# A change to a kernel

A Trainium2 kernel in raw Bass. Each change is traced through the code before it is run; then its result is given, and at the end why.

## The inputs

From the reference program:

~~~python
kernel_name = 'mk_sandwich_d2_jaxref_r8_11ab31'
~~~

The reference program's inputs, by name, type and shape:

~~~text
L0_attn_resid: float32 [1, 1024, 512]
L0_attn_Wq: float32 [512, 512]
L0_attn_Wk: float32 [512, 128]
L0_attn_Wv: float32 [512, 128]
L0_attn_Wo: float32 [512, 512]
L0_ffn_qweight_gu: uint32 [64, 2752]
L0_ffn_qzeros_gu: uint32 [4, 344]
L0_ffn_scales_gu: float32 [4, 2752]
L0_ffn_g_idx_gu: int32 [512]
L0_ffn_qweight_down: uint32 [172, 512]
L0_ffn_qzeros_down: uint32 [10, 64]
L0_ffn_scales_down: float32 [10, 512]
L0_ffn_g_idx_down: int32 [1376]
L1_attn_w_q: float32 [512, 4096]
L1_attn_w_k: float32 [512, 1024]
L1_attn_w_v: float32 [512, 1024]
L1_attn_w_o: float32 [4096, 512]
L1_ffn_W_base: float32 [512, 512]
L1_ffn_b_base: float32 [512]
L1_ffn_W_router: float32 [8, 512]
L1_ffn_lora_A: float32 [8, 16, 512]
L1_ffn_lora_B: float32 [8, 512, 16]
~~~

## The kernel

This version passes the check below. Parts that the changes do not touch are left out, as marked.

~~~python
from contextlib import ExitStack, contextmanager
import concourse.bass as bass
import concourse.mybir as mybir
F32 = mybir.dt.float32
F32R = mybir.dt.float32r
I32 = mybir.dt.int32
U32 = mybir.dt.uint32
ALU = mybir.AluOpType
ACT = mybir.ActivationFunctionType
AX = mybir.AxisListType
P = 128
T = 1024
D = 512
KT = D // P
TB = T // P
HALF = 512
EPS = 1e-5
MASKED = 1e30
HEADS = 32
KV = 8
GH = HEADS // KV
# ... lines 22 to 32 left out
class Core:
    def __init__(self, nc, ctx):
        self.nc, self.own = nc, []
        self.banks = [ctx.enter_context(nc.psum_tensor(f"bank{i}", [P, HALF], F32)) for i in range(4)]
        self.slots = [ctx.enter_context(nc.psum_tensor(f"slot{i}", [P, 2 * HALF], F32)) for i in range(2)]
    def sem(self, name):
        handle = self.nc.alloc_semaphore(name=name)
        self.own.append(handle)
        return handle
    @contextmanager
    def stage(self, name):
        before, self.own = self.own, []
        with ExitStack() as ctx:
            yield lambda n, shape, dt=F32: ctx.enter_context(self.nc.sbuf_tensor(f"{name}_{n}", shape, dt))
# ... lines 47 to 49 left out
def constants(core, tensors, ident_d, mask_d):
    nc = core.nc
    ident, mask, eps, ones = tensors
    loaded = core.sem("const_loaded")
    set_ = core.sem("const_set")
    with nc.Block() as block:
        @block.sync
        def _(sp):
            sp.dma_start(ident[:, :], ident_d).then_inc(loaded, 16)
            sp.dma_start(mask[:, :], mask_d).then_inc(loaded, 16)
            sp.wait_ge(loaded, 32)
        @block.vector
        def _(dve):
# ... lines 63 to 65 left out
def seam(core, name, consts, acc, xh, xl, x_src, x_dst, residual, last):
    nc = core.nc
    ident, mask, eps, ones = consts
    src = x_src.rearrange("(b p) d -> p b d", p=P)
    dst = x_dst.rearrange("(b p) d -> p b d", p=P) if x_dst is not None else None
    with core.stage(name) as sb:
# ... lines 72 to 88 left out
        with nc.Block() as block:
            @block.sync
            def _(sp):
# ... lines 92 to 98 left out
            @block.scalar
            def _(act):
# ... lines 101 to 105 left out
                if not last:
                    for n in range(2 * KT):
                        act.wait_ge(turned, n + 1)
                        k, h = n % KT, n // KT
                        act.activation(xh[:, k, h * HALF:(h + 1) * HALF], core.banks[n % 4][:, :],
                                       ACT.Copy).then_inc(hi_ready, 1)
            @block.vector
            def _(dve):
                count = [0]
                def statistics(i, h, ready):
# ... lines 116 to 119 left out
                    for n, b in enumerate(blocks):
# ... lines 121 to 129 left out
                if residual:
                    for h in range(2):
# ... lines 132 to 134 left out
                        for b in range(h * hb, (h + 1) * hb):
                            dve.tensor_scalar(acc[:, b, :], acc[:, b, :], mv[0][:, b, 0:1], rstd[0][:, b:b + 1],
                                              ALU.subtract, ALU.mult).then_inc(scaled, 1)
# ... lines 138 to 146 left out
                for h in range(2):
# ... lines 148 to 150 left out
                    for b in range(h * hb, (h + 1) * hb):
                        dve.tensor_scalar(xn[:, b, :], acc[:, b, :], mv[1][:, b, 0:1], rstd[1][:, b:b + 1],
                                          ALU.subtract, ALU.mult).then_inc(xn_ready, 1)
                for n in range(2 * KT):
# ... lines 155 to 157 left out
                    dve.tensor_tensor(xl[:, k, cols], core.banks[n % 4][:, :], xh[:, k, cols].bitcast(F32),
                                      ALU.subtract).then_inc(lo_ready, 1)
            @block.tensor
            def _(pe):
                if last:
                    return
                for n in range(2 * KT):
# ... lines 165 to 167 left out
                    for b in range(hb):
                        pe.wait_ge(xn_ready, h * hb + b + 1)
                        t = pe.transpose(core.banks[n % 4][:, b * P:(b + 1) * P], xn[:, h * hb + b, k * P:(k + 1) * P],
                                         ident[:, :])
                    t.then_inc(turned, 1)
def products(pe, out, pairs, start=True, stop=True):
    for n, (w, m) in enumerate(pairs):
        mm = pe.matmul(out, w, m, start=start and n == 0, stop=stop and n == len(pairs) - 1)
    return mm
def three(wh, wl, mh, ml):
    return [(wh, mh), (wh, ml), (wl, mh)]
def project_layer0(core, consts, xh, xl, wq_d, wk_d, wv_d, cos_d, sin_d, q_scr, k_scr, v0, v0l):
# ... lines 180 to 183 left out
    with core.stage("p0") as sb:
# ... lines 185 to 206 left out
        with nc.Block() as block:
            @block.sync
            def _(sp):
# ... lines 210 to 222 left out
            @block.scalar
            def _(act):
                act.wait_ge(w_loaded, 48)
                act.activation(wh[:, :, 0:SW], raw[:, :, :], ACT.Copy).then_inc(w_hi, 1)
                for n in range(CH):
# ... lines 228 to 230 left out
                    act.activation(rh[:, n % 2, :], rot[:, n % 2, :], ACT.Copy,
                                   scale=(-DH0 ** -0.5 if n // 2 < QK - 1 else 1.0)).then_inc(rh_ready, 1)
                act.wait_ge(v_proj, 1)
                for b in range(2):
                    act.activation(v0[:, 4 * b:4 * b + 4, :], core.banks[b][:, :].rearrange("p (b n) -> p b n", n=P),
                                   ACT.Copy).then_inc(v_hi, 1)
            @block.gpsimd
            def _(pool):
# ... lines 239 to 244 left out
            @block.vector
            def _(dve):
                dve.wait_ge(w_hi, 1)
                dve.tensor_tensor(wl[:, :, 0:SW], raw[:, :, :], wh[:, :, 0:SW].bitcast(F32),
                                  ALU.subtract).then_inc(w_split, 1)
                dve.wait_ge(tables, 32)
                for n in range(CH):
# ... lines 252 to 263 left out
                    dve.scalar_tensor_tensor(rl[:, n % 2, :], rot[:, n % 2, :], scale, rh[:, n % 2, :].bitcast(F32),
                                             ALU.mult, ALU.subtract).then_inc(rl_ready, 1)
                for b in range(2):
                    dve.wait_ge(v_hi, b + 1)
                    dve.tensor_tensor(v0l[:, 4 * b:4 * b + 4, :], core.banks[b][:, :].rearrange("p (b n) -> p b n", n=P),
                                      v0[:, 4 * b:4 * b + 4, :].bitcast(F32), ALU.subtract).then_inc(v_lo, 1)
            @block.tensor
            def _(pe):
                pe.wait_ge(w_split, 1)
                for b in range(TB):
                    toks = slice(b * P, (b + 1) * P)
                    vc = slice(D + P, SW)
                    pairs = [pr for k in range(KT)
                             for pr in three(xh[:, k, toks], xl[:, k, toks], wh[:, k, vc], wl[:, k, vc])]
                    mm = products(pe, core.banks[b // 4][:, (b % 4) * P:(b % 4 + 1) * P], pairs)
                mm.then_inc(v_proj, 1)
                pe.wait_ge(w_swap, 8)
                for n in range(CH):
                    m, h = n // 2, n % 2
                    cols = slice(h * HALF, (h + 1) * HALF)
                    if n >= 2:
                        pe.wait_ge(prod, 2 * (n - 1))
                    for s, base in ((0, 0), (1, SW)):
                        wc = slice(base + m * P, base + (m + 1) * P)
                        pairs = [pr for k in range(KT)
                                 for pr in three(wh[:, k, wc], wl[:, k, wc], xh[:, k, cols], xl[:, k, cols])]
                        mm = products(pe, core.slots[n % 2][:, s * HALF:(s + 1) * HALF], pairs)
                    mm.then_inc(proj, 1)
def attention(core, name, layer, consts, acc, xh, xl, io):
    nc = core.nc
    ident, mask, eps, ones = consts
    one = layer == 1
    UNITS = 2 * GH
# ... lines 297 to 332 stand in the diff
        return range(2, UNITS + 2 if has_next else UNITS)
    def tail(has_next):
        return [] if has_next else ([] if one else [("R", 1)]) + [("W", 4 + c) for c in range(4)]
    def schedule(has_next):
        return [it for u in units_of(has_next) for tile in steps(u, has_next) for it in tile] + tail(has_next)
    start = [("K", 0), ("VT", 0), ("VT", 1), ("Q", 0), ("V", GH), ("Q", 1)] if one else []
    start += [("S", u, b) for u in range(AHEAD) for b in (3, 2, 1, 0)]
    first = list(start)
    start += [it for u in range(2) for tile in steps(u, True) for it in tile]
    N0, N = len(start), len(schedule(True))
    assert N % 2 == 0
    place_start = {it: n - N0 for n, it in enumerate(start)}
    place_turn = {it: n for n, it in enumerate(schedule(True))}
    place_last = {it: n for n, it in enumerate(schedule(False))}
    HI0 = sum(it[0] in ("K", "Q", "V") for it in start)
    with core.stage(name) as sb:
        probs = [sb(f"probs{i}", [P, 18 * P]) for i in range(NB)]
        pt_h = sb("pt_h", [P, 4, HALF], F32R)
        pt_l = sb("pt_l", [P, 4, HALF], F32R)
# ... lines 352 to 354 left out
        AJ = 2 if one else 1
# ... lines 356 to 360 left out
        if one:
            qh, ql = sb("qh", [P, 2, T], F32R), sb("ql", [P, 2, T], F32R)
            kh, kl = sb("kh", [P, T], F32R), sb("kl", [P, T], F32R)
            vh, vl = sb("vh", [P, TB, P], F32R), sb("vl", [P, TB, P], F32R)
# ... lines 365 to 368 left out
        else:
            DQ = 4 * DH0
            q_stack = sb("q_stack", [DQ, GH, T], F32R)
            k_stack = sb("k_stack", [DQ, KV, T], F32R)
            v_pad = sb("v_pad", [P, TB, GH, P], F32R)
            spread = sb("spread", [P, TB, 2, GH, DH0])
# ... lines 375 to 378 left out
            SPREADS = 3 * GH
        tbank, obank = core.banks[0:2], core.banks[2:4]
        kv_loaded = core.sem(f"{name}_kv_loaded")
        q_loaded = [core.sem(f"{name}_q_loaded{i}") for i in range(2 if one else GH)]
# ... lines 383 to 394 left out
        pt_hi = core.sem(f"{name}_pt_hi")
        pt_lo = core.sem(f"{name}_pt_lo")
        pv_done = core.sem(f"{name}_pv_done")
# ... lines 398 to 402 left out
        OUTS = UNITS if one else 2
        HIS = 2 + GH
        W_FIRST = [("kv", 0), ("q", 0), ("q", 1), ("q", 2)]
        W_TURN = [("q", 3), ("wo", 0), ("wo", 1), ("kv", 1), ("q", GH), ("q", GH + 1), ("wo", 2), ("wo", 3), ("q", GH + 2)]
        W_LAST = [w for w in W_TURN if w[0] == "wo" or w[0] == "q" and w[1] < GH]
        NW = len(W_TURN)
        full = lambda g, n: (g + 1) * N + (N0 + n + 1)
        read = lambda g, n: g * N + (N0 + n + 1 + 2)
        vacant = lambda g, n: g * N + (N0 + n + 1)
        slot_of = lambda n: core.slots[(N0 + n) % 2]
        full_before = lambda g, it, first: g * N + max(N0 + place_turn[it] + 1, N + N0 + place_start[first] + 1)
        q_used = lambda g, j: (full(g, place_turn[("Q", j - 2)]) if ("Q", j - 2) in place_turn
                               else full_before(g, ("Q", j + 2), ("Q", j - 2)))
        read_before = lambda g, it, first: g * N + max(N0 + place_turn[it] + 3 - N, N0 + place_start[first] + 3)
# ... lines 417 to 423 stand in the diff
            return t[:, j, :].rearrange("p (a c) -> p a c", a=4)[:, 0:4:3, :]
        def bank_view(t, s):
            return t[:, s, :] if s else t[:, s, :].rearrange("p (a c) -> p a c", a=2)
        def bank_out(u):
            return obank[u % 2][:, :] if u % 2 else obank[u % 2][:, :].rearrange("p (a c) -> p a c", a=2)
        def turns(eng, turn):
            with eng.Fori(0, KV - 1) as g:
                turn(g, place_turn, True)
            turn(KV - 1, place_last, False)
        with nc.Block() as block:
            @block.sync
            def _(sp):
                def load_q(g, j):
                    for rows in range(4):
                        sp.dma_start(q_stack[rows * DH0:(rows + 1) * DH0, j, :].bitcast(F32),
                                     io["q"][rows % 2][bass.ds(g * (GH * DH0) + j * DH0, DH0), :]).then_inc(q_loaded[j], 16)
                def load(g, what, j):
                    if what == "kv":
                        sp.wait_ge(kv_split, g + (j + 1))
                        for s, w in enumerate((io["wk"], io["wv"])):
                            sp.dma_start(wkv_raw[:, :, s * P:(s + 1) * P],
                                         w.rearrange("(k p) n -> p k n", p=P)[:, :, bass.ds(g * P + j * P, P)]).then_inc(kv_loaded, 16)
                    elif what == "q":
                        sp.wait_ge(q_split, g * GH + (j + 1))
                        sp.dma_start(wq_raw[:, j % 2, :, :], io["wq"].rearrange("(k p) n -> p k n", p=P)
                                     [:, :, bass.ds(g * (GH * P) + j * P, P)]).then_inc(q_loaded[j % 2], 16)
                    else:
                        sp.wait_ge(wo_split, g * GH + (j + 1))
                        sp.dma_start(wo_raw[:, j % 2, :],
                                     io["wo"][bass.ds(g * (GH * P) + j * P, P), :]).then_inc(wo_loaded[j % 2], 16)
                def turn(g, place, has_next):
# ... lines 455 to 461 left out
                    for j in range(GH) if has_next else ():
                        sp.wait_ge(slot_full, full(g, place[("S", 2 * j + 1, 0)]) if j >= 2
                                   else full_before(g, ("S", 2 * j + 1 + UNITS, 0), ("S", 2 * j + 1, 0)))
# ... lines 465 to 468 left out
                else:
# ... lines 470 to 473 left out
                    for j in range(1, GH):
                        load_q(0, j)
                turns(sp, turn)
            @block.gpsimd
            def _(pool):
# ... lines 479 to 481 left out
                def split(raw, hi, lo, count, done):
# ... lines 483 to 485 left out
                    pool.tensor_tensor(lo, raw, hi.bitcast(F32), ALU.subtract).then_inc(done, 1)
                def prepare(g, what, j, count, place):
# ... lines 488 to 492 left out
                    elif what == "q":
                        pool.wait_ge(q_loaded[j % 2], g * 32 + (j // 2) * 16 + 16)
                        if place is place_start and j == 2:
                            pool.wait_ge(slot_full, full(0, place_start[("Q", 0)]))
# ... lines 497 to 503 left out
                def place_v(g, j):
                    pool.sem_inc(own_pool, 1)
                    for part, t in ((0, io["v0"]), (1, io["v0l"])):
                        c = part * 64 + j * DH0
                        pool.tensor_copy(v_pad[:, :, j, c:c + DH0], t[:, :, bass.ds(g * DH0, DH0)]).then_inc(kv_split, 1)
                def spread_inverses(g, u):
                    pool.wait_ge(inv_done, g * UNITS + (u + 1))
                    if u >= UNITS:
                        pool.wait_ge(slot_full, full(g, place_turn[("R", u - UNITS)]))
# ... lines 513 to 517 left out
                    for first, b, n in blocks:
                        pool.tensor_copy(spread[:, first:first + n, :, u // 2 % GH, :],
                                         rinv[:, u % NB, b:b + n].unsqueeze(2).unsqueeze(3).to_broadcast([P, n, 2, DH0])
                                         ).then_inc(inv_spread, 1)
                def low_out(g, e):
                    pool.wait_ge(out_hi, g * OUTS + (e + 1))
                    pool.sem_inc(own_pool, 1)
                    pool.tensor_tensor(out_view(at_l, 0, e), bank_view(scaled, e), out_view(at_h, 0, e).bitcast(F32),
                                       ALU.subtract).then_inc(out_lo, 1)
                def turn(g, place, has_next):
                    if one:
                        for n, (what, j) in enumerate(W_TURN if has_next else W_LAST):
                            prepare(g, what, j, g * NW + (n + 1 + len(W_FIRST)), place)
                        return
                    for u in units_of(has_next):
                        if u >= UNITS:
                            low_out(g, u - UNITS)
# ... lines 535 to 539 left out
                        if has_next and u % 2 == 0:
                            pool.wait_ge(pv_done, g * TURN + (first_tile[u] + 4))
# ... lines 542 to 545 left out
                if one:
                    for n, (what, j) in enumerate(W_FIRST):
                        prepare(0, what, j, n + 1, place_start)
                else:
                    pool.memset(v_pad[:, :, :, :].bitcast(F32), 0.0).then_inc(pad_zero, 1)
                    pool.wait_ge(pad_zero, 1)
                    for j in range(GH):
# ... lines 553 to 556 left out
            @block.scalar
            def _(act):
                def high(g, n, count, dst, scale):
                    act.wait_ge(slot_full, full(g, n))
                    act.activation(dst, slot_of(n)[:, :], ACT.Copy, scale=scale).then_inc(hi_done, 1)
                def exp(g, n, u, b):
                    i = u % NB
                    act.wait_ge(slot_free, read(g, n))
                    act.activation(block_of(u, b), block_of(u, b), ACT.Exp, bias=low[:, i, b:b + 1],
                                   scale=-1.0, accum_out=sums[:, i, b:b + 1]).then_inc(exp_done, 1)
                def item(g, place, it):
# ... lines 568 to 570 left out
                    elif it[0] == "K":
                        high(g, n, 0, kh[:, :], 1.0)
                    elif it[0] == "V":
                        high(g, n, 1, vh[:, :, :].rearrange("p b n -> p (b n)"), 1.0)
                    elif it[0] == "Q":
                        high(g, n, 2, qh[:, it[1] % 2, :], -DH1 ** -0.5)
                    elif it[0] == "R":
                        s = it[1]
                        act.wait_ge(out_scaled, g * OUTS + (s + 1 + 2))
                        act.activation(out_view(at_h, 0, s), bank_view(scaled, s), ACT.Copy).then_inc(out_hi, 1)
                def high_out(g, place, u):
                    act.wait_ge(pv_done, g * TURN + (first_tile[u + 1] + 4))
                    if u >= 4:
                        act.wait_ge(slot_full, full(g, place[("W", 7 if u >= UNITS else 3)]))
                    act.activation(out_view(at_h, u // 2 % AJ, u), bank_out(u), ACT.Copy).then_inc(out_hi, 1)
                def unit(g, place, has_next, u):
                    late = []
                    for kb, its in enumerate(steps(u, has_next)):
# ... lines 589 to 598 stand in the diff
                            item(g, place, it)
                        late = [it for it in its if it[0] in "SR"]
                    for it in late:
                        item(g, place, it)
                def turn(g, place, has_next):
                    for u in units_of(has_next):
                        unit(g, place, has_next, u)
                    if one and not has_next:
                        high_out(g, place, UNITS - 1)
                    for it in tail(has_next):
                        item(g, place, it)
                for it in first:
                    item(0, place_start, it)
# ... lines 612 to 614 left out
            @block.vector
            def _(dve):
                dve.sem_inc(slot_free, 2)
                dve.sem_inc(pt_lo, 2)
# ... lines 619 to 623 left out
                def low_part(g, n, count, hi, lo, scale):
                    dve.wait_ge(hi_done, count)
                    dve.scalar_tensor_tensor(lo, slot_of(n)[:, :], scale, hi.bitcast(F32), ALU.mult,
                                             ALU.subtract).then_inc(slot_free, 1)
                def minimum(g, n, u, b):
# ... lines 629 to 631 left out
                    dve.tensor_tensor_reduce(block_of(u, b), slot_of(n)[:, 0:w], mask[:, T - w:T], 1.0, 3e38,
                                             ALU.add, ALU.min, low[:, i, b:b + 1]).then_inc(slot_free, 1)
                def item(g, place, it, his):
# ... lines 635 to 637 left out
                    elif it[0] == "K":
# ... lines 639 to 642 left out
                    elif it[0] == "V":
                        low_part(g, n, his + 1, vh[:, :, :].rearrange("p b n -> p (b n)"),
                                 vl[:, :, :].rearrange("p b n -> p (b n)"), 1.0)
                    elif it[0] == "Q":
                        low_part(g, n, his + 1, qh[:, it[1] % 2, :], ql[:, it[1] % 2, :], -DH1 ** -0.5)
                    elif it[0] == "R":
# ... lines 649 to 652 left out
                        dve.wait_ge(pv_done, g * TURN + (first_tile[UNITS - 1 + s] + 4))
                        dve.wait_ge(out_lo, g * OUTS + (s + 1))
                        dve.tensor_tensor(scaled[:, s, :], obank[s][:, :], scale_of[:, s, :], ALU.mult).then_inc(out_scaled, 1)
# ... lines 656 to 660 left out
                def invert(g, u):
# ... lines 662 to 664 left out
                    dve.wait_ge(exp_done, g * (4 * UNITS) + 4 * (u + 1))
                    dve.reciprocal(rinv[:, u % NB, :], sums[:, u % NB, :]).then_inc(inv_done, 1)
                def normalise(g, u, b):
                    dve.wait_ge(inv_done, g * UNITS + (u + 1))
                    dve.tensor_scalar(block_of(u, b), block_of(u, b), rinv[:, u % NB, b:b + 1], None,
                                      ALU.mult).then_inc(norm_done, 1)
                def low_out(g, u):
                    dve.wait_ge(out_hi, g * OUTS + (u + 1))
                    j = u // 2 % AJ
                    dve.tensor_tensor(out_view(at_l, j, u), bank_out(u), out_view(at_h, j, u).bitcast(F32),
                                      ALU.subtract).then_inc(out_lo, 1)
                def unit(g, place, has_next, u, his):
                    for kb, its in enumerate(steps(u, has_next)):
                        for it in its:
# ... lines 679 to 691 stand in the diff
                            if one:
                                normalise(g, v, b)
                        for it in its:
                            if it[0] not in "SV":
                                item(g, place, it, g * HIS + his)
                                his += it[0] in ("K", "Q")
                    return his
                def turn(g, place, has_next):
                    his = HI0
                    for u in units_of(has_next):
                        his = unit(g, place, has_next, u, his)
                    if one and not has_next:
                        low_out(g, UNITS - 1)
# ... lines 705 to 707 left out
                for it in first:
                    item(0, place_start, it, his)
                    his += it[0] in ("K", "Q", "V")
                for u in range(NORM_AHEAD):
# ... lines 712 to 717 left out
            @block.tensor
            def _(pe):
                pe.sem_inc(pv_done, 4)
                pe.sem_inc(slot_full, N)
                def project(out, hi, lo):
                    for h in range(2):
                        cols = slice(h * HALF, (h + 1) * HALF)
                        pairs = [pr for k in range(KT) for pr in three(hi(k), lo(k), xh[:, k, cols], xl[:, k, cols])]
                        mm = products(pe, out[:, cols], pairs)
                    return mm
                def item(g, place, it):
# ... lines 729 to 731 left out
                    if it[0] == "K":
                        pe.wait_ge(kv_split, g + (2 + (it[1] > 0)))
                        mm = project(out, lambda k: wkvh[:, k, 0:P], lambda k: wkvl[:, k, 0:P])
                    elif it[0] == "VT":
                        cols = slice(it[1] * HALF, (it[1] + 1) * HALF)
                        mm = products(pe, out[:, 0:HALF], [pr for k in range(KT) for pr in three(
                            wkvh[:, k, P:2 * P], wkvl[:, k, P:2 * P], xh[:, k, cols], xl[:, k, cols])])
                    elif it[0] == "R":
                        w = UNITS - 2 + it[1]
                        pe.wait_ge(inv_spread, g * SPREADS + (3 * (w // 2) + 2 + w % 2))
                        for i, b in enumerate(BLOCKS[it[1]]):
                            mm = pe.matmul(out[:, i * P:(i + 1) * P], spread[:, b, :, :, :].rearrange("p s j i -> p (s j i)"),
                                           ident[:, :], start=True, stop=True)
                    elif it[0] == "V":
                        pe.wait_ge(slot_free, read(g, place[("VT", 1)]))
                        for b in range(TB):
                            mm = pe.transpose(out[:, b * P:(b + 1) * P], vt[:, b * P:(b + 1) * P], ident[:, :])
                    elif it[0] == "Q":
                        j = it[1]
                        pe.wait_ge(q_split, g * GH + (j + 1 + 2))
                        mm = project(out, lambda k: wqh[:, j % 2, k, :], lambda k: wql[:, j % 2, k, :])
                    elif it[0] == "S":
                        u, b = it[1], it[2]
                        j, w = u // 2, width(u, b)
                        gs = g + (1 if u >= UNITS else 0)
                        if one and u % 2 == 0 and b == 3:
                            if ("Q", j) in place:
                                pe.wait_ge(slot_free, read(g, max(place[("Q", j)], place.get(("K", j), -N0))))
                            else:
                                pe.wait_ge(slot_free, read_before(g, ("Q", j + GH), ("Q", j)))
                        if not one and u % 2 == 0 and b == 3:
                            pe.wait_ge(q_loaded[j % GH], g * 64 + (64 if j < GH else 128))
# ... lines 764 to 766 left out
                        for c0 in range(0, w, HALF):
                            c1 = min(c0 + HALF, w)
                            if one:
                                pairs = three(qh[:, j % 2, qc], ql[:, j % 2, qc], kh[:, c0:c1], kl[:, c0:c1])
                            else:
                                pairs = [(q_stack[:, j % GH, qc], k_stack[:, bass.ds(gs, 1), c0:c1]
                                          .rearrange("p g t -> p (g t)"))]
                            mm = products(pe, out[:, c0:c1], pairs)
                    else:
                        half, c = it[1] // 4, it[1] % 4
                        if c == 0 and one:
                            pe.wait_ge(wo_split, g * GH + (2 * half + 2 + 2))
                            pe.wait_ge(out_lo, g * OUTS + (4 * half + 4 + 2))
                        elif c == 0:
                            pe.wait_ge(wo_split, g + 2)
                            pe.wait_ge(out_lo, g * OUTS + (OUTS + 2))
                        for b in (2 * c, 2 * c + 1):
                            toks = slice(b * P, (b + 1) * P)
                            pairs = [pr for j in range(AJ) for pr in three(at_h[:, j, toks], at_l[:, j, toks],
                                                                           wo_h[:, j, :], wo_l[:, j, :])]
# ... lines 787 to 793 stand in the diff
                    if kb == 0 and one and place is place_start:
                        pe.wait_ge(slot_free, read(g, place_start[("V", GH)]))
                    if kb == 0 and one:
                        pe.wait_ge(out_lo, g * OUTS + (u + 1))
                    if kb == 0 and not one:
# ... lines 799 to 833 stand in the diff
                if not one:
                    pe.wait_ge(kv_loaded, 64)
                else:
                    pe.wait_ge(kv_split, 2)
                for it in first:
                    item(0, place_start, it)
                for u in range(2):
                    unit(0, place_start, True, u)
                turns(pe, turn)
def swiglu(core, consts, acc, xh, xl, io):
    nc = core.nc
    G, GD, WIDE = GU_GROUPS, DN_GROUPS, 2 * INTER
    CHUNKS = 3
    with core.stage("f0") as sb:
# ... lines 848 to 869 left out
        S = {n: core.sem(f"f0_{n}") for n in (
            "tables",
            "acc_zero",
            "ids_done",
            "zero_bits",
            "zeros_done",
# ... lines 876 to 900 left out
        def first_tile(f):
# ... lines 902 to 912 left out
        with nc.Block() as block:
            @block.sync
            def _(sp):
# ... lines 916 to 935 left out
            @block.gpsimd
            def _(pool):
                pool.sem_inc(S["h_lo"], 2)
                pool.memset(acc[:, :, :], 0.0).then_inc(S["acc_zero"], 1)
                for n, (t, h, l) in enumerate(((sc["gu"], sch_gu, scl_gu), (sc["dn"], sch_dn, scl_dn))):
                    pool.wait_ge(S["scale_hi"], n + 1)
                    a, b = (h[:, :], l[:, :]) if n else (h[:, :, :].rearrange("g s n -> g (s n)"), l[:, :, :].rearrange("g s n -> g (s n)"))
                    pool.tensor_tensor(b, t[:, :], a.bitcast(F32), ALU.subtract).then_inc(S["scale_lo"], 1)
                def low(f, par, c, F):
# ... lines 945 to 947 left out
                    pool.tensor_tensor(l, flat(weight[:, (par + c) % 2, :], c, F), h.bitcast(F32),
                                       ALU.subtract).then_inc(S["w_lo"], 1)
                def body(f, par, F, F_next):
                    for h in range(2):
# ... lines 952 to 956 left out
                        pool.tensor_tensor(hl[0:F, cols], hid[0:F, h, :], hh[0:F, cols].bitcast(F32),
                                           ALU.subtract).then_inc(S["h_lo"], 1)
# ... lines 959 to 963 left out
            @block.scalar
            def _(act):
                act.wait_ge(S["tables"], 8 * 16)
                act.activation(sch_gu[:, :, :].rearrange("g s n -> g (s n)"), sc["gu"][:, :], ACT.Copy).then_inc(S["scale_hi"], 1)
                act.activation(sch_dn[:, :], sc["dn"][:, :], ACT.Copy).then_inc(S["scale_hi"], 1)
                def hot(f, par, F):
                    act.wait_ge(S["selected"], f * CHUNKS)
                    act.activation(hot_tile[:, par, 0:F], hot_dn[:, bass.ds(f * P, F)].bitcast(F32), ACT.Copy).then_inc(S["hot_copied"], 1)
                def high(f, par, c, F):
                    h, l = parts(par, c, F)
                    act.wait_ge(S["weight_done"], f * CHUNKS + (c + 1))
                    act.activation(h, flat(weight[:, (par + c) % 2, :], c, F), ACT.Copy).then_inc(S["w_hi"], 1)
                def body(f, par, F, F_next):
                    for h in range(2):
# ... lines 978 to 986 left out
                        act.activation(hh[0:F, cols], hid[0:F, h, :], ACT.Copy).then_inc(S["h_hi"], 1)
# ... lines 988 to 990 left out
                act.activation(hot_tile[:, 0, :], hot_dn[:, 0:P].bitcast(F32), ACT.Copy).then_inc(S["hot_copied"], 1)
# ... lines 992 to 994 left out
            @block.vector
            def _(dve):
# ... lines 997 to 1034 left out
                def weights(f, par, c, F):
                    n = (par + c) % 2
                    begin = first_tile(f)
# ... lines 1038 to 1041 left out
                    dve.tensor_tensor(flat(diff[:, n, :], c, F), chunk(nibble, par, c, F), flat(zero_bank, c, F),
                                      ALU.subtract).then_inc(S["diff_done"], 1)
# ... lines 1044 to 1056 left out
                def body(f, par, F, F_next):
                    if F_next:
                        unpack(f + 1, 1 - par, F_next)
                    for h in range(2):
# ... lines 1061 to 1063 left out
                        if h == 0 and not first_tile(f):
# ... lines 1065 to 1076 left out
            @block.tensor
            def _(pe):
# ... lines 1079 to 1083 left out
                def select(f, par, c, F):
                    if c or not first_tile(f):
                        pe.wait_ge(S["weight_done"], f * CHUNKS + c)
                    if c == 2:
# ... lines 1088 to 1091 left out
                        mm = pe.matmul(scale_bank[0:F, :], hot, scl_dn[:, :], start=False, stop=True)
                    else:
                        pe.sem_inc(S["own_pe"], 1)
                        for i in range(2):
# ... lines 1096 to 1101 left out
                            mm = pe.matmul(so, hot, scl_gu[:, :, cols], start=False, stop=True)
                    mm.then_inc(S["selected"], 1)
                def down(f, par, half, F):
                    pe.wait_ge(S["w_lo"], f * CHUNKS + 3)
                    pe.wait_ge(S["h_lo"], f * 2 + (half + 1 + 2))
                    for b in range(4 * half, 4 * half + 4):
# ... lines 1108 to 1110 left out
                        mm = products(pe, dn_bank(b), three(hh[0:F, toks], hl[0:F, toks], dh[0:F, par, :], dl[0:F, par, :]))
                        mm.then_inc(S["dn"], 1)
                def body(f, par, F, F_next):
                    for h in range(2):
# ... lines 1115 to 1121 left out
                        for s in range(2):
                            pairs = [pr for k in range(KT) for pr in three(wh[:, par, k, s, 0:F], wl[:, par, k, s, 0:F],
                                                                           xh[:, k, cols], xl[:, k, cols])]
                            mm = products(pe, gu_bank[h][0:F, s * HALF:(s + 1) * HALF], pairs)
                        mm.then_inc(S["gu"], 1)
                        if h == 0 and not first_tile(f):
# ... lines 1128 to 1135 left out
def lora_mixture(core, consts, acc, xh, xl, io):
    nc = core.nc
    ident, mask, eps, ones = consts
    ER = EXPERTS * RANK
    with core.stage("m") as sb:
# ... lines 1141 to 1153 left out
        before = sb("before", [P, EXPERTS, EXPERTS])
# ... lines 1155 to 1170 left out
        with nc.Block() as block:
            @block.sync
            def _(sp):
# ... lines 1174 to 1180 left out
            pieces = [(k, slice(0, D), wth[:, k, 0:D], wtl[:, k, 0:D]) for k in range(KT)]
            pieces += [(KT, slice(0, HALF), wth[:, :, D:D + ER], wtl[:, :, D:D + ER])]
            pieces += [(KT + 1, slice(0, KT * EXPERTS), wth[:, :, D + ER:NW], wtl[:, :, D + ER:NW])]
            pieces += [(KT + 2, slice(0, D), bth[:, :], btl[:, :])]
# ... lines 1185 to 1193 left out
            @block.scalar
            def _(act):
                for n, cols, h_, l_ in pieces:
                    act.wait_ge(turned, n + 1)
                    act.activation(h_, bank_view(n, cols), ACT.Copy).then_inc(hi, 1)
                act.wait_ge(logits_done, 1)
                act.activation(logits[:, :], core.slots[1][0:EXPERTS, :], ACT.Copy).then_inc(logits_copied, 1)
# ... lines 1201 to 1203 left out
                act.activation(h[:, :], core.slots[0][:, :], ACT.Copy).then_inc(h_copied, 1)
                for b in range(TB):
                    if b == TB // 2:
                        act.wait_ge(ht, 1)
                        act.activation(hth[:, :], hg[:, :], ACT.Copy).then_inc(hth_ready, 1)
                    act.wait_ge(base, b + 1)
                    act.activation(acc[:, b, :], core.banks[b % 4][:, :], ACT.Copy).then_inc(base_copied, 1)
            @block.gpsimd
            def _(pool):
                pool.wait_ge(r, 14)
                pool.tensor_copy(gates[:, :, :, :], gated[:, :, :].unsqueeze(3).to_broadcast([P, TB, EXPERTS, RANK])).then_inc(spread, 1)
            @block.vector
            def _(dve):
                for n, cols, h_, l_ in pieces:
                    dve.wait_ge(hi, n + 1)
                    dve.tensor_tensor(l_, bank_view(n, cols), h_.bitcast(F32), ALU.subtract).then_inc(lo, 1)
# ... lines 1220 to 1228 left out
                step(dve.tensor_tensor(prob[:, :, :], core.banks[3][:, 0:TB * EXPERTS].rearrange("p (b e) -> p b e", b=TB),
                                       top[:, :].unsqueeze(2).to_broadcast([P, TB, EXPERTS]), ALU.subtract))
# ... lines 1231 to 1250 left out
                dve.tensor_tensor(htl[:, :], hg[:, :], hth[:, :].bitcast(F32), ALU.subtract).then_inc(htl_ready, 1)
# ... lines 1252 to 1255 left out
            @block.tensor
            def _(pe):
                pe.wait_ge(loaded, 16 * (5 + KT))
                for n in range(KT + 3):
# ... lines 1260 to 1262 left out
                    for k in range(KT):
                        if n < KT:
                            t = pe.transpose(bank[:, k * P:(k + 1) * P], wb[:, k, n * P:(n + 1) * P], ident[:, :])
                        elif n == KT:
                            t = pe.transpose(bank[:, k * P:(k + 1) * P], la[:, k * P:(k + 1) * P], ident[:, :])
                        elif n == KT + 1:
                            t = pe.transpose(bank[:, k * EXPERTS:(k + 1) * EXPERTS], wr[:, k * P:(k + 1) * P],
                                             ident[0:EXPERTS, 0:EXPERTS])
                        else:
                            t = pe.transpose(bank[:, k * P:(k + 1) * P],
                                             lb[:, k, :, :].rearrange("p e r -> p (e r)"), ident[:, :])
# ... lines 1274 to 1276 left out
                def turned_product(out, c0, c1):
                    for n in range(2):
                        cols = slice(n * HALF, (n + 1) * HALF)
                        mm = products(pe, out[:, cols], [pr for k in range(KT) for pr in three(wth[:, k, c0:c1], wtl[:, k, c0:c1],
                                                                                             *x_of(k, cols))])
                    return mm
# ... lines 1283 to 1285 left out
                for b in range(TB):
                    t = pe.transpose(core.banks[3][:, b * EXPERTS:(b + 1) * EXPERTS], logits[:, b * P:(b + 1) * P],
                                     ident[0:EXPERTS, 0:EXPERTS])
                t.then_inc(route, 1)
                for b in range(TB):
# ... lines 1291 to 1295 left out
                    if b == TB // 2:
                        pe.wait_ge(spread, 1)
                        for a in range(TB):
                            t = pe.transpose(core.slots[1][:, a * P:(a + 1) * P],
                                             gates[:, a, :, :].rearrange("p e r -> p (e r)"), ident[:, :])
                        t.then_inc(gates_turned, 1)
                    products(pe, core.banks[b % 4][:, :],
                             [pr for k in range(KT) for pr in three(*x_of(k, toks), wth[:, k, 0:D], wtl[:, k, 0:D])], True, False)
                    mm = pe.matmul(core.banks[b % 4][:, :], ones[0:1, :], bias[0:1, :], start=False, stop=True)
                    mm.then_inc(base, 1)
                pe.wait_ge(htl_ready, 1)
                for b in range(TB):
# ... lines 1308 to 1310 left out
                    products(pe, lora_bank(b), three(hth[:, toks], htl[:, toks], bth[:, :], btl[:, :])).then_inc(outs, 1)
def program(nc, io, out):
    with ExitStack() as ctx:
        core = Core(nc, ctx)
        sb = lambda n, shape, dt=F32: ctx.enter_context(nc.sbuf_tensor(n, shape, dt))
        ident, mask, eps, ones = sb("ident", [P, P]), sb("mask", [P, T]), sb("eps", [P, 1]), sb("ones", [P, P])
        consts = (ident, mask, eps, ones)
# ... lines 1318 to 1321 left out
        constants(core, consts, io["ident"], io["mask"])
        resid = io["L0_attn_resid"].rearrange("b t d -> (b t) d")
        with nc.sbuf_tensor("v0", [P, TB, P], F32R) as v0, nc.sbuf_tensor("v0l", [P, TB, P], F32R) as v0l:
            with nc.sbuf_tensor("xh0", [P, KT, T], F32R) as xh, nc.sbuf_tensor("xl0", [P, KT, T], F32R) as xl:
# ... lines 1326 to 1344 left out
def shape_constants():
# ... lines 1346 to 1351 left out
    scaled = np.where(freq < f32(lo / context), freq / f32(factor), freq)
# ... lines 1353 to 1355 left out
    freq = np.where(mid, mixed, scaled).astype(f32)
    phase = (f32(2.0 * math.pi) * np.arange(T).astype(f32)[:, None] * freq[None, :]).astype(f32)
    cos, sin = np.cos(phase).T, np.sin(phase).T
    return {
        "cos": np.ascontiguousarray(np.tile(np.concatenate([cos, cos]), (P // DH0, 1)), dtype=f32),
        "sin": np.ascontiguousarray(np.tile(np.concatenate([-sin, sin]), (P // DH0, 1)), dtype=f32),
        "ident": np.eye(P, dtype=f32),
# ... lines 1363 to 1385 left out
~~~

## The check

Each version is built for the chip and then run in the instruction-level simulator with its race detector on. The run must end, and the outputs must be finite and agree with the reference within bounds. A version can fail by a data race, a semaphore race, a deadlock, NaN or inf, wrong values, a read of memory that it has not written, or a refusal by the build. The simulator fills memory that was never written with NaN and refuses most reads of bytes that still belong to an earlier tile.

## Change 1, to the kernel above

~~~diff
--- before.py
+++ after.py
@@ -297,36 +297,36 @@
     AHEAD = 2
     NB = 2 * AHEAD
     BLOCKS = ((0, 1, 6, 7), (2, 3, 4, 5))
-    KBS = (8, 6)
-    TURN = GH * sum(KBS)
+    TILES = (((0,), (1,), (2, 3), (4, 5), (6, 7)), ((0,), (1,), (2,), (3,), (4, 5)))
+    NT = 5
+    TURN = UNITS * NT
     LAG = 2
-    first_tile = [sum(KBS[v % 2] for v in range(u)) for u in range(UNITS + 3)]
-    S_AT = ((1, 3, 5, 6), (0, 1, 3, 4)) if one else ((0, 2, 4, 6), (0, 1, 3, 4))
-    NORM_AT = (2, 1)
+    first_tile = [NT * u for u in range(UNITS + 3)]
+    S_AT = (0, 1, 2, 3)
     NORM_AHEAD = 1
     def steps(u, has_next):
         v = u + AHEAD
-        out = [[] for _ in range(KBS[u % 2])]
+        out = [[] for _ in range(NT)]
         if v < UNITS or has_next:
-            for b, t in zip((3, 2, 1, 0), S_AT[u % 2]):
+            for b, t in zip((3, 2, 1, 0), S_AT):
                 out[t].append(("S", v, b))
         j = (u + 3) // 2
         if one and u % 2 and (j < GH or has_next):
-            out[2].append(("Q", j))
+            out[1].append(("Q", j))
         if one and u == UNITS - 3 and has_next:
-            out[5].append(("K", GH))
+            out[4].append(("K", GH))
         if one and u == UNITS - 2 and has_next:
             out[2].append(("VT", 0))
             out[4].append(("VT", 1))
         if one and u == UNITS:
             out[2].append(("V", GH))
         if one and u in (UNITS // 2, UNITS):
-            for c, t in enumerate((2, 4, 6, 7)):
+            for c, t in enumerate((2, 3, 4, 4)):
                 out[t].append(("W", (4 if u == UNITS else 0) + c))
         if not one and u in (UNITS - 1, UNITS):
             out[2].append(("R", u - (UNITS - 1)))
         if not one and u == UNITS + 1:
-            for c, t in enumerate((1, 2, 4, 5)):
+            for c, t in enumerate((1, 2, 3, 4)):
                 out[t].append(("W", 4 + c))
         return out
     def units_of(has_next):
@@ -417,7 +417,13 @@
         width = lambda u, b: (BLOCKS[u % 2][b] + 1) * P
         offset = lambda u, b: sum(width(u, a) for a in range(b))
         block_of = lambda u, b: probs[u % NB][:, offset(u, b):offset(u, b) + width(u, b)]
-        tile_col = lambda u, kb: sum(q < kb for q in BLOCKS[u % 2]) * P
+        queries = lambda u, kb: sum(q >= kb for q in BLOCKS[u % 2])
+        tile_width = lambda u, t: sum(queries(u, kb) for kb in TILES[u % 2][t]) * P
+        def pieces(u, t):
+            at = 0
+            for kb in TILES[u % 2][t]:
+                yield kb, at, queries(u, kb)
+                at += queries(u, kb) * P
         def out_view(t, j, u):
             if u % 2:
                 return t[:, j, 2 * P:6 * P]
@@ -589,10 +595,10 @@
                         for it in its:
                             if it[0] == "V":
                                 item(g, place, it)
-                        n, c = first_tile[u] + kb, tile_col(u, kb)
+                        n, w = first_tile[u] + kb, tile_width(u, kb)
                         act.wait_ge(turned, g * TURN + (n + 1))
                         act.wait_ge(pv_done, g * TURN + (n + 1))
-                        act.activation(pt_h[:, n % 4, c:HALF], tbank[n % 2][:, c:HALF], ACT.Copy).then_inc(pt_hi, 1)
+                        act.activation(pt_h[:, n % 4, 0:w], tbank[n % 2][:, 0:w], ACT.Copy).then_inc(pt_hi, 1)
                         if one and kb == LAG - 1 and u:
                             high_out(g, place, u - 1)
                         for it in [it for it in its if it[0] in "KQ"] + late:
@@ -679,13 +685,13 @@
                             if it[0] in "SV":
                                 item(g, place, it, g * HIS + his)
                                 his += it[0] == "V"
-                        n, c = first_tile[u] + kb, tile_col(u, kb)
+                        n, w = first_tile[u] + kb, tile_width(u, kb)
                         dve.wait_ge(pt_hi, g * TURN + (n + 1))
-                        dve.tensor_tensor(pt_l[:, n % 4, c:HALF], tbank[n % 2][:, c:HALF],
-                                          pt_h[:, n % 4, c:HALF].bitcast(F32), ALU.subtract).then_inc(pt_lo, 1)
+                        dve.tensor_tensor(pt_l[:, n % 4, 0:w], tbank[n % 2][:, 0:w],
+                                          pt_h[:, n % 4, 0:w].bitcast(F32), ALU.subtract).then_inc(pt_lo, 1)
                         if one and kb == LAG - 1 and u:
                             low_out(g, u - 1)
-                        v, b = u + NORM_AHEAD, kb - NORM_AT[u % 2]
+                        v, b = u + NORM_AHEAD, kb
                         if 0 <= b < 4 and (v < UNITS or has_next):
                             if b == 0:
                                 invert(g, v)
@@ -787,7 +793,7 @@
                             mm = products(pe, out[:, (b % 2) * HALF:(b % 2 + 1) * HALF], pairs)
                     mm.then_inc(slot_full, 1)
                 def times_v(g, place, u, kb):
-                    n, j, s, c = first_tile[u] + kb, u // 2 % GH, u % 2, tile_col(u, kb)
+                    n, j, s = first_tile[u] + kb, u // 2 % GH, u % 2
                     pe.wait_ge(pt_lo, g * TURN + (n + 1 + 2))
                     if kb == 0 and one and u == UNITS:
                         pe.wait_ge(slot_free, read(g, place_turn[("V", GH)]))
@@ -799,35 +805,38 @@
                         pe.wait_ge(kv_split, g * 8 + (2 * (u // 2 + 1) + 1))
                         if j == 0:
                             pe.wait_ge(out_scaled, g * OUTS + (u % UNITS + 1 + (OUTS if u >= UNITS else 0)))
-                    ph, pl = pt_h[:, n % 4, c:HALF], pt_l[:, n % 4, c:HALF]
-                    if one:
-                        pairs = three(vh[:, kb, :], vl[:, kb, :], ph, pl)
-                    else:
-                        pairs = [(v_pad[:, kb, j, :], ph), (v_pad[:, kb, j, :], pl)]
-                    first = kb == 0 and (one or j == 0)
-                    final = kb == KBS[s] - 1 and (one or j == GH - 1)
-                    products(pe, obank[s][:, c:HALF], pairs, first, final).then_inc(pv_done, 1)
+                    for block, at, q in pieces(u, kb):
+                        ph, pl = (t[:, n % 4, at:at + q * P] for t in (pt_h, pt_l))
+                        if one:
+                            pairs = three(vh[:, block, :], vl[:, block, :], ph, pl)
+                        else:
+                            pairs = [(v_pad[:, block, j, :], ph), (v_pad[:, block, j, :], pl)]
+                        first_product = block == 0 and (one or j == 0)
+                        final_product = block == max(BLOCKS[s]) and (one or j == GH - 1)
+                        mm = products(pe, obank[s][:, HALF - q * P:HALF], pairs, first_product, final_product)
+                    mm.then_inc(pv_done, 1)
                 def unit(g, place, has_next, u):
                     for kb, its in enumerate(steps(u, has_next)):
                         for it in its:
                             item(g, place, it)
-                        n, c = first_tile[u] + kb, tile_col(u, kb)
+                        n = first_tile[u] + kb
                         if kb == 0:
                             pe.wait_ge(norm_done if one else exp_done, g * (4 * UNITS) + 4 * (u + 1))
                         pe.wait_ge(pt_lo, g * TURN + (n + 1))
-                        for b in range(c // P, 4):
-                            t = pe.transpose(tbank[n % 2][:, b * P:(b + 1) * P],
-                                             block_of(u, b)[:, kb * P:(kb + 1) * P], ident[:, :])
+                        for block, at, q in pieces(u, kb):
+                            for i in range(q):
+                                t = pe.transpose(tbank[n % 2][:, at + i * P:at + (i + 1) * P],
+                                                 block_of(u, 4 - q + i)[:, block * P:(block + 1) * P], ident[:, :])
                         t.then_inc(turned, 1)
                         if kb >= LAG:
                             times_v(g, place, u, kb - LAG)
                         elif u:
-                            times_v(g, place, u - 1, KBS[(u - 1) % 2] + kb - LAG)
+                            times_v(g, place, u - 1, NT + kb - LAG)
                 def turn(g, place, has_next):
                     for u in units_of(has_next):
                         unit(g, place, has_next, u)
                     if not has_next:
-                        for kb in range(KBS[1] - LAG, KBS[1]):
+                        for kb in range(NT - LAG, NT):
                             times_v(g, place, UNITS - 1, kb)
                     for it in tail(has_next):
                         item(g, place, it)
~~~

### Trace

1. Hunks in order.
- Hunk 1: `KBS` becomes `TILES`/`NT = 5`; `TURN` = 40 (was 56); `first_tile[u] = 5u`; S items at tiles 0..3; Q to tile 1, K to tile 4, W to (2,3,4,4) for layer 1 and (1,2,3,4) for layer 0. Touches the order in `core.slots` and counts of `slot_full`, `slot_free`, `hi_done`.
- Hunk 2: `tile_col` replaced by `queries`, `tile_width`, `pieces`.
- Hunk 3: ScalarE copies `tbank[n % 2][:, 0:w]` into `pt_h`.
- Hunk 4: VectorE writes `pt_l[:, n % 4, 0:w]`; `invert`/`normalise` run at `b = kb`.
- Hunks 5 and 6: `times_v` and the transposes loop over `pieces`; `obank[s][:, HALF - q*P:HALF]`; `pv_done`, `turned` once per tile.

2. Shapes. Even unit, `BLOCKS` (0,1,6,7): `queries` is 4, 3, then 2 for kb 2..6, 1 for kb 7; widths 512, 384, 512, 512, 384. Odd unit, (2,3,4,5): 4, 4, 4, 3, then 2+1; widths 512, 512, 512, 384, 384. All fit `HALF`. Even tile 4: block 6 at 0 with q=2 reads `block_of(u,2)` (896 wide) and `block_of(u,3)` at 768:896; block 7 at 256 reads `block_of(u,3)` at 896:1024. In bounds; readers take exactly the columns transposed. Operand memories and dtypes are unchanged.

3. Accumulation. `first_product` holds only on block 0, q=4, the whole bank; later blocks add into columns 0:512 (blocks 1 and 2 of odd units), 128:512, 256:512, 384:512, the old `tile_col` ranges. `final_product` falls on block 7 or 5. The Trainium skill, PSUM — Partial Sum Buffer, states that `first_mm` clears bits only in the bank holding its output, so transposes into `tbank` leave `obank` alone.

4. Tile counters. `TURN` 40 is divisible by 4 and 2, so unit 8 of turn g (n=40) and unit 0 of turn g+1 share slot indices. Transposes of tile n wait `pt_lo >= n+1` (preload 2): tile n-2 read. ScalarE waits `pv_done >= n+1` (preload 4): tile n-4 multiplied. `times_v` waits `n+3`: its own tile. One increment on the last matmul suffices: the Trainium skill, TensorE: Matmul & The Clock Gate, states that matmuls complete in program order.

5. Does the earlier `invert` close a cycle? In unit u, VectorE runs S(u+2,3), `pt_l` tile 0, then `invert(g, u+1)` needing exp (u+1, 0). That S item sits at tile 3 of unit u-1; `late` runs its exp at tile 4 after `pt_h`, needing only the minimum from tile 3. No cycle. `normalise` ends at kb 3, before TensorE waits `norm_done` at unit u+1.

6. `probs` reuse, `NB` = 4. S(u+2, b) writes the buffer of unit u-2, transposed earlier. VectorE has passed `pt_hi` for all tiles of unit u-1, each after `turned`. For `low`/`sums`/`rinv`, lines 629-631 and 662-664 are left out; layer 1 orders them through exp_done and VectorE's own chain. In layer 0, `invert(v)` overwrites `rinv` of v-4, read by GpSimd `spread_inverses`; it moved one or two tiles earlier within the same unit, and no printed order for it depends on the tile.

7. Q item, tile 1 of odd u. Example u=3, j=3, writes `qh[:, 1]`, last read by S(3,·) in unit 1; S(5,·) in unit 3 reads `qh[:, 0]`. ScalarE waits `slot_full` of Q, later on TensorE than those reads. `hi_done` order: Q3 (u=3), Q4 and K (u=5), Q5 (u=7), V (u=8), Q6 (u=9): six, equal to `HIS`, and in the same order on both engines. N = 32+4+1+2+1+8 = 48 for layer 1, 32+2+4 = 38 for layer 0: even.

8. Is `slot_free` incremented in schedule order? VectorE takes "SV" items before `pt_l`, others after. Tile lists: [S,Q], [S,VT], [S,V,W4] in unit 8 tile 2, [S,W], [W,W], layer 0 [S,R], [S,W]. S or V always leads, so list order holds.

9. Slot cycles. The vacancy wait (lines 729-731) is left out; `vacant` means item n-2 has been read. Unit 8 tile 2: W4 needs S read, done by VectorE before `pt_l` tile 2; V needs tile 1's S. W4 also waits `out_lo` for unit 7, produced at kb 1, after `times_v(7, 4)` issued at kb 1. Tile 3: S needs V read (ScalarE V before `pt_h` tile 2, VectorE before `pt_l`); W5 needs W4 read after `pt_l` tile 2, whose transposes are already issued. Tile 4: W6 needs tile 3's S, W7 needs W5, read after `pt_l` tile 3. Next unit's first S needs W6, after `pt_l` tile 4. Unit 3 tile 2's S needs tile 1's S; tile 3's... item after that needs Q read: `low_part` after `pt_l` tile 1 and `low_out`, with ScalarE `high_out` needing `pv_done` of unit 2's last tile, issued at kb 1. Correction: S at tile 2 needs S of tile 1, S at tile 3 needs S-order item Q only at n-2 from tile 2's successor, i.e. tile 3 minus one; either way it is issued after TensorE's kb 1. No cycle.

10. K: last S with the old `kh` is S(7,0) at tile 3 of unit 5; K at tile 4 follows. S(8,3) at unit 6 tile 0 waits `read` of max(Q4, K); ScalarE and VectorE handle K after tile 4 of unit 5. Closed by that wait.

11. V overwrites `vh` at unit 8 tile 2. The last reader, `times_v(7, 4)`, is issued at kb 1, before V's transposes, so `slot_full` of V covers it. `times_v(8, 0)` waits `read(V)`. `vt` is rewritten at unit 6, after V of the previous turn was read.

12. `at_h`: `high_out(u>=4)` waits W3 or W7. u=4 is handled in unit 5 kb 1, W3 sits in unit 4 tile 4; u=8 likewise with W7. Both precede. GpSimd order: `wo` 2 needs W3-side release in unit 4, `q` 3 before unit 3 tile 1, `q` 4 before unit 5, `kv` before K; same units as before, so the order stays satisfiable. `q` 6 feeds unit 9.

13. Layer 0. R0 at unit 7 tile 2 needs `inv_spread` for unit 6 (inverted in unit 5); VectorE waits `pv_done >= first_tile[7]+4`, issued at unit 7 kb 1. R1 at unit 8 likewise. `times_v(8,0)` waits `out_scaled` of R0. ScalarE handles R1 late at unit 8 tile 3; `low_out(g,1)` opens GpSimd's u=9 after `place_v` waiting `pv_done` of unit 7; W4 at unit 9 tile 1 waits `out_lo`. `times_v(8,0)` at unit 8 tile 2 needs `place_v(·,0)`, done at GpSimd's u=2. Lines 535-545 are left out. ScalarE's `late` grows by nothing at tile 4 (no S or R), so every exp finishes inside its unit. In the last turn, R0 is at unit 7, R1 and W in the tail after the final `times_v`.

14. Weighing. Shapes, accumulation and counters agree; no printed wait forms a cycle. The riskiest accesses are the V copy into `vh`, closed by `act.wait_ge(slot_full, full(g, n))`, and the new paired-block writes into `obank`, closed by `first_product = block == 0 and (one or j == 0)`. A possible fault remains a race on `rinv` or `spread` from the earlier `invert`, in omitted lines. The version is expected to pass.

Verdict before the run: it passes the check (chance of passing: 77 in 100).

### Result

The version passed the check.

## Why change 1 passed

A near version failed with a data race:

~~~text
PsumBankConflict: PSUM bank conflict (core 0): Activation READ(bank0) and the earlier PE WRITE(bank0) both use PSUM bank 0, partitions 0-31, and nothing orders them: the earlier instruction is PE instruction #402 and engine Activation is only synchronized with PE instructions through #393.
Prior Instruction I-2587 :  PE Matmult out=[dt.float32@bank0_set+384:[[512, 128], [1, 128]]] in=[dt.float32@ident_set:[[128, 128], [1, 128]], dt.float32@a0_probs0_set+1792:[[2304, 128], [1, 128]]] start_tensor_calc=True stop_tensor_calc=True is_transpose=True tile_size=(128, 128) tile_position=(0, 0)  update:S[a0_turned]++1
[cut]
~~~

From that version to this one (the hunks that bear on the fault; 4 others are left out):

~~~diff
--- before.py
+++ after.py
@@ -418,12 +418,11 @@
         offset = lambda u, b: sum(width(u, a) for a in range(b))
         block_of = lambda u, b: probs[u % NB][:, offset(u, b):offset(u, b) + width(u, b)]
-        def shift_of(u, kb):
-            return HALF // 2 if (first_tile[u] + kb) // 2 % 2 and tile_col(u, kb) >= HALF // 2 else 0
-        def tile_before(u, kb):
-            span = lambda m: range(tile_col(*where[m]) - shift_of(*where[m]), HALF - shift_of(*where[m]), P)
-            n = first_tile[u] + kb
-            return next((m for m in range(n - 2, n - 7, -2) if m < 0 or set(span(m)) & set(span(n))))
-        where = [(u, kb) for u in range(UNITS + 2) for kb in range(KBS[u % 2])]
-        tile_col = lambda u, kb: sum(q < kb for q in BLOCKS[u % 2]) * P
+        queries = lambda u, kb: sum(q >= kb for q in BLOCKS[u % 2])
+        tile_width = lambda u, t: sum(queries(u, kb) for kb in TILES[u % 2][t]) * P
+        def pieces(u, t):
+            at = 0
+            for kb in TILES[u % 2][t]:
+                yield kb, at, queries(u, kb)
+                at += queries(u, kb) * P
         def out_view(t, j, u):
             if u % 2:
@@ -597,9 +596,8 @@
                             if it[0] == "V":
                                 item(g, place, it)
-                        n, c = first_tile[u] + kb, tile_col(u, kb)
+                        n, w = first_tile[u] + kb, tile_width(u, kb)
                         act.wait_ge(turned, g * TURN + (n + 1))
                         act.wait_ge(pv_done, g * TURN + (n + 1))
-                        sh = shift_of(u, kb)
-                        act.activation(pt_h[:, n % 4, c:HALF], tbank[n % 2][:, c - sh:HALF - sh], ACT.Copy).then_inc(pt_hi, 1)
+                        act.activation(pt_h[:, n % 4, 0:w], tbank[n % 2][:, 0:w], ACT.Copy).then_inc(pt_hi, 1)
                         if one and kb == LAG - 1 and u:
                             high_out(g, place, u - 1)
@@ -809,35 +806,36 @@
                         if j == 0:
                             pe.wait_ge(out_scaled, g * OUTS + (u % UNITS + 1 + (OUTS if u >= UNITS else 0)))
-                    ph, pl = pt_h[:, n % 4, c:HALF], pt_l[:, n % 4, c:HALF]
-                    if one:
-                        pairs = three(vh[:, kb, :], vl[:, kb, :], ph, pl)
-                    else:
-                        pairs = [(v_pad[:, kb, j, :], ph), (v_pad[:, kb, j, :], pl)]
-                    first = kb == 0 and (one or j == 0)
-                    final = kb == KBS[s] - 1 and (one or j == GH - 1)
-                    products(pe, obank[s][:, c:HALF], pairs, first, final).then_inc(pv_done, 1)
+                    for block, at, q in pieces(u, kb):
+                        ph, pl = (t[:, n % 4, at:at + q * P] for t in (pt_h, pt_l))
+                        if one:
+                            pairs = three(vh[:, block, :], vl[:, block, :], ph, pl)
+                        else:
+                            pairs = [(v_pad[:, block, j, :], ph), (v_pad[:, block, j, :], pl)]
+                        first_product = block == 0 and (one or j == 0)
+                        final_product = block == max(BLOCKS[s]) and (one or j == GH - 1)
+                        mm = products(pe, obank[s][:, HALF - q * P:HALF], pairs, first_product, final_product)
+                    mm.then_inc(pv_done, 1)
                 def unit(g, place, has_next, u):
                     for kb, its in enumerate(steps(u, has_next)):
                         for it in its:
                             item(g, place, it)
-                        n, c = first_tile[u] + kb, tile_col(u, kb)
+                        n = first_tile[u] + kb
                         if kb == 0:
                             pe.wait_ge(norm_done if one else exp_done, g * (4 * UNITS) + 4 * (u + 1))
-                        sh = shift_of(u, kb)
-                        if tile_before(u, kb) >= 0:
-                            pe.wait_ge(pt_lo, g * TURN + (tile_before(u, kb) + 1 + 2))
-                        for b in range(c // P, 4):
-                            t = pe.transpose(tbank[n % 2][:, b * P - sh:(b + 1) * P - sh],
-                                             block_of(u, b)[:, kb * P:(kb + 1) * P], ident[:, :])
+                        pe.wait_ge(pt_lo, g * TURN + (n + 1))
+                        for block, at, q in pieces(u, kb):
+                            for i in range(q):
+                                t = pe.transpose(tbank[n % 2][:, at + i * P:at + (i + 1) * P],
+                                                 block_of(u, 4 - q + i)[:, block * P:(block + 1) * P], ident[:, :])
                         t.then_inc(turned, 1)
                         if kb >= LAG:
                             times_v(g, place, u, kb - LAG)
                         elif u:
-                            times_v(g, place, u - 1, KBS[(u - 1) % 2] + kb - LAG)
+                            times_v(g, place, u - 1, NT + kb - LAG)
                 def turn(g, place, has_next):
                     for u in units_of(has_next):
                         unit(g, place, has_next, u)
                     if not has_next:
-                        for kb in range(KBS[1] - LAG, KBS[1]):
+                        for kb in range(NT - LAG, NT):
                             times_v(g, place, UNITS - 1, kb)
                     for it in tail(has_next):
~~~

The exposed place is the reuse of `tbank[n % 2]`: every second tile shares a bank. `pe.wait_ge(pt_lo, g * TURN + (n + 1))` keeps it safe. With `dve.sem_inc(pt_lo, 2)`, tile n's transposes start only after VectorE has read tile n-2, and that read follows ScalarE's copy through `pt_hi`.

The deciding rule comes from the Trainium skill, PSUM — Partial Sum Buffer: two engines on one bank and quadrant collide even on disjoint columns, so the guard must go by bank. The message agrees.

The near version guarded by address. `shift_of` moved every second narrow tile of a bank to the bank's other half, and `tile_before` waited only for the last tile with overlapping columns. The named transpose reads `a0_probs0_set+1792`: 128 + 256 + 896 = 1280 for `block_of(0, 3)`, plus 4 × 128, so unit 0, tile 4, writing `bank0_set+384`. Tile 4 covers columns 256:512, tile 2 is shifted to 0:256, so `tile_before` gives 0. The ScalarE read is likely tile 2's `pt_h` copy from `bank0`, unordered against those transposes.

The passing version packs narrow key blocks into one tile through `pieces` and keeps the unconditional wait. On the chip this was not run.

The trace in hindsight. Step 4 decided it: `pt_lo >= n+1` with preload 2 means tile n-2 has been read. It did not state the bank-collision rule, and step 14 ranked `vh` and `obank` as riskiest rather than `tbank`, where the near version failed. No step's conclusion is shown false, but two statements are loose. Step 8's "S or V always leads" does not hold for its own `[W,W]`, nor for K or VT alone at tile 4; those lists hold no S or V, so their order stands. Step 13's "Lines 535-545 are left out" includes two printed lines, `if has_next and u % 2 == 0:` and its `pv_done` wait. Step 9's correction resolves to this: in unit 3 the S of tile 2 follows the S of tile 1, and the S of tile 3 follows Q. Steps 6, 9, 12 and 13 rested on left-out lines: the `rinv` guard, the vacancy wait, the `wo` release and the calls of `place_v`. The pass settles the `rinv`/`spread` doubt and the cycle checks for the simulator only.

To carry over. When a change repacks or shifts tiles inside a shared PSUM bank, check that TensorE's wait covers the bank's previous ScalarE and VectorE readers whatever their columns, not only the last tile at overlapping addresses.
